# Scratch operations on GpSimd ahead of its convolution step and indirect DMAs, with a small shared scratch tile and removal of dead conditional expressions

A Trainium2 kernel in raw Bass, reviewed for correctness before it was run.

## The reference

~~~python
import numpy as np
import jax
import jax.numpy as jnp
def _softmax(x, axis=-1):
    return jax.nn.softmax(x, axis=axis)
def _gelu(x):
    return jax.nn.gelu(x, approximate=True)
def _silu(x):
    return jax.nn.silu(x)
def _sigmoid(x):
    return jax.nn.sigmoid(x)
def _layernorm(x, axis=-1, eps=1e-05):
    m = jnp.mean(x, axis=axis, keepdims=True)
    v = jnp.var(x, axis=axis, keepdims=True)
    return (x - m) / jnp.sqrt(v + eps)
def _scatter_add(tgt, idx, src, axis=0):
    return tgt.at[idx].add(src)
def _segment_sum(src, seg, n):
    return jax.ops.segment_sum(src, seg, n)
kernel_name = 'mk_recurrent_d2_jaxref_r4_1934f0'
def setup_inputs(seed: int=0):
    np.random.seed(seed)
    _w = jnp.asarray
    def _L0_attn_setup():
        import jax, jax.numpy as jnp
        import numpy as np
        B, T, D_IN, D_OUT, NH = (4, 512, 256, 256, 16)
        HD = D_OUT // NH
        SCALE = 1.0 / float(np.sqrt(HD))
        key = jax.random.key(seed)
        k1, k2, k3 = jax.random.split(key, 3)
        x = jax.random.normal(k1, (B, T, D_IN), dtype=jnp.float32)
        w_qkv = jax.random.normal(k2, (3 * D_OUT, D_IN), dtype=jnp.float32) / np.sqrt(D_IN)
        w_out = jax.random.normal(k3, (D_OUT, D_OUT), dtype=jnp.float32) / np.sqrt(D_OUT)
        return {'x': x, 'w_qkv': w_qkv, 'w_out': w_out}
    _L0_attn_in = _L0_attn_setup()
    def _L0_ffn_setup():
        import jax, jax.numpy as jnp
        import numpy as np
        DIM = 256
        HIDDEN = 768
        SCALE = 1.0 / 127.0
        def _dequant(w_int, dtype):
            return w_int.astype(dtype) * jnp.asarray(SCALE, dtype)
        key = jax.random.key(seed)
        k_x, k_g, k_u, k_d = jax.random.split(key, 4)
        x = jax.random.normal(k_x, (4, 512, DIM), dtype=jnp.float32)
        w_gate = jax.random.randint(k_g, (HIDDEN, DIM), -127, 128, dtype=jnp.int32)
        w_up = jax.random.randint(k_u, (HIDDEN, DIM), -127, 128, dtype=jnp.int32)
        w_down = jax.random.randint(k_d, (DIM, HIDDEN), -127, 128, dtype=jnp.int32)
        return {'x': x, 'w_gate': w_gate, 'w_up': w_up, 'w_down': w_down}
    _L0_ffn_in = _L0_ffn_setup()
    def _L1_attn_setup():
        import jax, jax.numpy as jnp
        import numpy as np
        from jax import lax
        D_MODEL = 256
        SEQ_LEN = 2048
        ORDER = 2
        BATCH = 2
        def _hyena_fwd(x, in_proj_w, in_proj_b, short_w, short_b, fw1, fb1, fw2, fb2, fw3, fb3, out_w, out_b):
            B, L, C = x.shape
            proj = (x @ in_proj_w + in_proj_b).reshape(B, L, C, ORDER + 1)
            v = proj[..., 0]
            x_branches = [proj[..., i] for i in range(1, ORDER + 1)]
            vc = v.transpose(0, 2, 1)
            vc = lax.conv_general_dilated(vc, short_w, window_strides=(1,), padding=((1, 1),), feature_group_count=C, dimension_numbers=('NCH', 'OIH', 'NCH'))
            v = (vc + short_b[None, :, None]).transpose(0, 2, 1)
            pos = jnp.linspace(0.0, 1.0, L, dtype=x.dtype)[:, None]
            h = jax.nn.gelu(pos @ fw1 + fb1, approximate=False)
            h = jax.nn.gelu(h @ fw2 + fb2, approximate=False)
            coefs = (h @ fw3 + fb3).reshape(L, C, ORDER)
            n = 2 * L
            v_fft = jnp.fft.rfft(v, n=n, axis=1)
            output = v
            for i in range(ORDER):
                h_fft = jnp.fft.rfft(coefs[:, :, i], n=n, axis=0)
                conv = jnp.fft.irfft(v_fft * h_fft[None], n=n, axis=1)[:, :L, :]
                output = x_branches[i] * conv
            return output @ out_w + out_b
        key = jax.random.key(seed)
        ks = jax.random.split(key, 16)
        s = 0.02
        return {'x': jax.random.normal(ks[0], (BATCH, SEQ_LEN, D_MODEL), jnp.float32), 'in_proj_w': jax.random.normal(ks[1], (D_MODEL, D_MODEL * (ORDER + 1)), jnp.float32) * s, 'in_proj_b': jax.random.normal(ks[2], (D_MODEL * (ORDER + 1),), jnp.float32) * s, 'short_w': jax.random.normal(ks[3], (D_MODEL, 1, 3), jnp.float32) * 0.5, 'short_b': jax.random.normal(ks[4], (D_MODEL,), jnp.float32) * s, 'fw1': jax.random.normal(ks[5], (1, 64), jnp.float32) * 0.5, 'fb1': jax.random.normal(ks[6], (64,), jnp.float32) * s, 'fw2': jax.random.normal(ks[7], (64, 128), jnp.float32) * 0.1, 'fb2': jax.random.normal(ks[8], (128,), jnp.float32) * s, 'fw3': jax.random.normal(ks[9], (128, D_MODEL * ORDER), jnp.float32) * 0.05, 'fb3': jax.random.normal(ks[10], (D_MODEL * ORDER,), jnp.float32) * s, 'out_w': jax.random.normal(ks[11], (D_MODEL, D_MODEL), jnp.float32) * s, 'out_b': jax.random.normal(ks[12], (D_MODEL,), jnp.float32) * s}
    _L1_attn_in = _L1_attn_setup()
    def _L1_ffn_setup():
        import jax, jax.numpy as jnp
        import numpy as np
        B, S, D, DO = (4, 512, 256, 256)
        E, K = (20, 2)
        key = jax.random.key(seed)
        ks = jax.random.split(key, 6)
        sc_d = 1.0 / np.sqrt(D)
        sc_h = 1.0 / np.sqrt(D // 4)
        return {'x': jax.random.normal(ks[0], (B, S, D), jnp.float32), 'wg1': jax.random.normal(ks[1], (D, D // 4), jnp.float32) * sc_d, 'bg1': jnp.zeros((D // 4,), jnp.float32), 'wg2': jax.random.normal(ks[2], (D // 4, 2 * E), jnp.float32) * sc_h, 'bg2': jnp.zeros((2 * E,), jnp.float32), 'We': jax.random.normal(ks[3], (E, D, DO), jnp.float32) * sc_d, 'be': jnp.zeros((E, DO), jnp.float32)}
    _L1_ffn_in = _L1_ffn_setup()
    _d = {'L0_attn_x': _L0_attn_in['x'], 'L0_attn_w_qkv': _L0_attn_in['w_qkv'], 'L0_attn_w_out': _L0_attn_in['w_out'], 'L0_ffn_w_gate': _L0_ffn_in['w_gate'], 'L0_ffn_w_up': _L0_ffn_in['w_up'], 'L0_ffn_w_down': _L0_ffn_in['w_down'], 'L1_attn_in_proj_w': _L1_attn_in['in_proj_w'], 'L1_attn_in_proj_b': _L1_attn_in['in_proj_b'], 'L1_attn_short_w': _L1_attn_in['short_w'], 'L1_attn_short_b': _L1_attn_in['short_b'], 'L1_attn_fw1': _L1_attn_in['fw1'], 'L1_attn_fb1': _L1_attn_in['fb1'], 'L1_attn_fw2': _L1_attn_in['fw2'], 'L1_attn_fb2': _L1_attn_in['fb2'], 'L1_attn_fw3': _L1_attn_in['fw3'], 'L1_attn_fb3': _L1_attn_in['fb3'], 'L1_attn_out_w': _L1_attn_in['out_w'], 'L1_attn_out_b': _L1_attn_in['out_b'], 'L1_ffn_wg1': _L1_ffn_in['wg1'], 'L1_ffn_bg1': _L1_ffn_in['bg1'], 'L1_ffn_wg2': _L1_ffn_in['wg2'], 'L1_ffn_bg2': _L1_ffn_in['bg2'], 'L1_ffn_We': _L1_ffn_in['We'], 'L1_ffn_be': _L1_ffn_in['be']}
    _x0 = _d['L0_attn_x']
    _d['L0_attn_x'] = jax.random.normal(jax.random.fold_in(jax.random.key(seed), 1), (8, 512, 256), dtype=_x0.dtype)
    del _x0
    return _d
def reference(L0_attn_x, L0_attn_w_qkv, L0_attn_w_out, L0_ffn_w_gate, L0_ffn_w_up, L0_ffn_w_down, L1_attn_in_proj_w, L1_attn_in_proj_b, L1_attn_short_w, L1_attn_short_b, L1_attn_fw1, L1_attn_fb1, L1_attn_fw2, L1_attn_fb2, L1_attn_fw3, L1_attn_fb3, L1_attn_out_w, L1_attn_out_b, L1_ffn_wg1, L1_ffn_bg1, L1_ffn_wg2, L1_ffn_bg2, L1_ffn_We, L1_ffn_be):
    def _L0_attn_ref(x, w_qkv, w_out):
        import jax, jax.numpy as jnp
        import numpy as np
        B, T, D_IN, D_OUT, NH = (4, 512, 256, 256, 16)
        HD = D_OUT // NH
        SCALE = 1.0 / float(np.sqrt(HD))
        b, t, _ = x.shape
        qkv = jnp.einsum('btd,ed->bte', x, w_qkv)
        qkv = qkv.reshape(b, t, 3, NH, HD)
        q, k, v = jnp.moveaxis(qkv, 2, 0)
        scores = jnp.einsum('bqhd,bkhd->bhqk', q, k) * SCALE
        causal_bias = (1.0 - jnp.tril(jnp.ones((t, t), dtype=x.dtype))) * -10000.0
        scores = scores + causal_bias
        attn = jax.nn.softmax(scores, axis=-1)
        out = jnp.einsum('bhqk,bkhd->bqhd', attn, v)
        out = out.reshape(b, t, D_OUT)
        return jnp.einsum('btd,ed->bte', out, w_out)
    def _L0_ffn_ref(x, w_gate, w_up, w_down):
        import jax, jax.numpy as jnp
        import numpy as np
        DIM = 256
        HIDDEN = 768
        SCALE = 1.0 / 127.0
        def _dequant(w_int, dtype):
            return w_int.astype(dtype) * jnp.asarray(SCALE, dtype)
        wg = _dequant(w_gate, x.dtype)
        wu = _dequant(w_up, x.dtype)
        wd = _dequant(w_down, x.dtype)
        gate = jnp.einsum('bsd,hd->bsh', x, wg)
        up = jnp.einsum('bsd,hd->bsh', x, wu)
        h = jax.nn.silu(gate) * up
        return jnp.einsum('bsh,dh->bsd', h, wd)
    def _L1_attn_ref(x, in_proj_w, in_proj_b, short_w, short_b, fw1, fb1, fw2, fb2, fw3, fb3, out_w, out_b):
        import jax, jax.numpy as jnp
        import numpy as np
        from jax import lax
        D_MODEL = 256
        SEQ_LEN = 2048
        ORDER = 2
        BATCH = 2
        def _hyena_fwd(x, in_proj_w, in_proj_b, short_w, short_b, fw1, fb1, fw2, fb2, fw3, fb3, out_w, out_b):
            B, L, C = x.shape
            proj = (x @ in_proj_w + in_proj_b).reshape(B, L, C, ORDER + 1)
            v = proj[..., 0]
            x_branches = [proj[..., i] for i in range(1, ORDER + 1)]
            vc = v.transpose(0, 2, 1)
            vc = lax.conv_general_dilated(vc, short_w, window_strides=(1,), padding=((1, 1),), feature_group_count=C, dimension_numbers=('NCH', 'OIH', 'NCH'))
            v = (vc + short_b[None, :, None]).transpose(0, 2, 1)
            pos = jnp.linspace(0.0, 1.0, L, dtype=x.dtype)[:, None]
            h = jax.nn.gelu(pos @ fw1 + fb1, approximate=False)
            h = jax.nn.gelu(h @ fw2 + fb2, approximate=False)
            coefs = (h @ fw3 + fb3).reshape(L, C, ORDER)
            n = 2 * L
            v_fft = jnp.fft.rfft(v, n=n, axis=1)
            output = v
            for i in range(ORDER):
                h_fft = jnp.fft.rfft(coefs[:, :, i], n=n, axis=0)
                conv = jnp.fft.irfft(v_fft * h_fft[None], n=n, axis=1)[:, :L, :]
                output = x_branches[i] * conv
            return output @ out_w + out_b
        return _hyena_fwd(x, in_proj_w, in_proj_b, short_w, short_b, fw1, fb1, fw2, fb2, fw3, fb3, out_w, out_b)
    def _L1_ffn_ref(x, wg1, bg1, wg2, bg2, We, be):
        import jax, jax.numpy as jnp
        import numpy as np
        B, S, D, DO = (4, 512, 256, 256)
        E, K = (20, 2)
        Bv, Sv, Dv = x.shape
        xf = x.reshape(-1, Dv)
        h = jax.nn.gelu(xf @ wg1 + bg1, approximate=False)
        logits = (xf @ 0.0 + (h @ wg2 + bg2))[:, :E] if False else (h @ wg2 + bg2)[:, :E]
        probs = jax.nn.softmax(logits, axis=-1)
        top_vals, top_idx = jax.lax.top_k(probs, K)
        N = xf.shape[0]
        gates = jnp.zeros((N, E), xf.dtype).at[jnp.arange(N)[:, None], top_idx].set(top_vals)
        def body(y, eb):
            We_e, be_e, g_e = eb
            return (y + g_e[:, None] * (xf @ We_e + be_e), None)
        y0 = jnp.zeros((N, be.shape[-1]), xf.dtype)
        y, _ = jax.lax.scan(body, y0, (We, be, gates.T))
        return y.reshape(Bv, Sv, -1)
    x = L0_attn_x
    xn = _layernorm(x, axis=-1)
    s = _L0_attn_ref(xn, L0_attn_w_qkv, L0_attn_w_out)
    g = _silu(_L0_ffn_ref(xn, L0_ffn_w_gate, L0_ffn_w_up, L0_ffn_w_down))
    x = x + s * g
    xn = _layernorm(x, axis=-1)
    s = _L1_attn_ref(xn, L1_attn_in_proj_w, L1_attn_in_proj_b, L1_attn_short_w, L1_attn_short_b, L1_attn_fw1, L1_attn_fb1, L1_attn_fw2, L1_attn_fb2, L1_attn_fw3, L1_attn_fb3, L1_attn_out_w, L1_attn_out_b)
    g = _silu(_L1_ffn_ref(xn, L1_ffn_wg1, L1_ffn_bg1, L1_ffn_wg2, L1_ffn_bg2, L1_ffn_We, L1_ffn_be))
    x = x + s * g
    return x
_drawn_inputs = setup_inputs
def setup_inputs(seed=0):
    import zlib
    import numpy as np
    out = dict(_drawn_inputs(seed))
    spreads = {'L1_ffn_bg1': (0.0, 0.1), 'L1_ffn_bg2': (0.0, 0.1), 'L1_ffn_be': (0.0, 0.1)}
    factors = {}
    for name, (base, spread) in spreads.items():
        noise = np.random.default_rng([zlib.crc32(name.encode()), seed]).standard_normal(out[name].shape)
        drawn = base * np.exp(spread * noise) if base else spread * noise
        out[name] = jnp.asarray(drawn.astype(out[name].dtype))
    for name, factor in factors.items():
        out[name] = (out[name] * factor).astype(out[name].dtype)
    return out
~~~

## The kernel before

This version passed the check below.

Parts that the change does not touch are left out, as marked.

~~~python
import math
import numpy as np
import concourse.bass as bass
from concourse import mybir
from contextlib import ExitStack
F32 = mybir.dt.float32
F32R = mybir.dt.float32r
F16 = mybir.dt.float16
I32 = mybir.dt.int32
U32 = mybir.dt.uint32
ALU = mybir.AluOpType
ACT = mybir.ActivationFunctionType
AX = mybir.AxisListType
P = 128
B, T, C = 8, 512, 256
NT = T // P
CC = C // P
NH, HD = 16, 16
NG, GH = 4, 4
SCALE = 1.0 / math.sqrt(HD)
FF = 768
NF = FF // P
QSCALE = 1.0 / 127.0
EPS = 1e-5
MASK = -10000.0 / SCALE
KS = 96
HG = 64
NE, TOPK = 20, 2
NBLK = B * T * TOPK // P + NE
FQ = 512
NQ = FQ // P
HI, LO = 0, 1
M0 = 64
PAIRS = ((HI, HI), (HI, LO), (LO, HI))
Q_PARTS, K_PARTS = zip(*PAIRS)
# ... lines 36 to 39 left out
def program(nc, x, wqkvT, woutT, wguT, wdT, wg1, bg1, wg2, bg2, winT, bin_, short, wo2, bo2, fw1, fb1, fw2, fb2,
            fw3, fb3, We, be, ident_c, ramp_c, pos_c, dft_c, idft_c, out):
    x1_rows = nc.dram_tensor("x1_rows", (B, T, C), F32, kind="Internal").ap()
    xn2_rows = nc.dram_tensor("xn2_rows", (B, T, C), F32, kind="Internal").ap()
    xn2T_parts = nc.dram_tensor("xn2T_parts", (B, P, 2, CC, T), F32, kind="Internal").ap()
    qk_parts = nc.dram_tensor("qk_parts", (2, 2, P, 2, T), F32, kind="Internal").ap()
    slots_in = nc.dram_tensor("slots_in", (NBLK * P, C), F32, kind="Internal").ap()
    slots_out = nc.dram_tensor("slots_out", (NBLK * P, C), F32, kind="Internal").ap()
    ctx = ExitStack()
    with ctx:
        sem = lambda name: ctx.enter_context(nc.semaphore(name))
# ... lines 51 to 88 left out
        V = keep("V", [P, NT, NH, 2 * HD])
        G = keep("G", [P, NT, C])
# ... lines 91 to 125 left out
        PS = ctx.enter_context(nc.psum_tensor("PS", [P, 8, T], F32))
# ... lines 127 to 129 left out
        with nc.Block() as block:
            @block.sync
            def _(sp):
                sp.dma_start(st_qkv[:, :, :], wqkvT.rearrange("(c p) n -> p c n", p=P)).then_inc(w_in, 16)
                sp.dma_start(st_out[:, :, :], woutT.rearrange("(c p) n -> p c n", p=P)).then_inc(w_in, 16)
                sp.dma_start(st_g1[:, :, :], wg1.rearrange("(c p) n -> p c n", p=P)).then_inc(w_in, 16)
                sp.dma_start(ident[:, :], ident_c).then_inc(w_in, 16)
                sp.dma_start(st_gu[:, :, :], wguT.rearrange("(c p) n -> p c n", p=P)).then_inc(w_in, 16)
                sp.dma_start(st_d[:, :, :], wdT.rearrange("(c p) n -> p c n", p=P)).then_inc(w_in, 16)
# ... lines 139 to 151 left out
            def _(act):
# ... lines 153 to 155 left out
                act.activation(Wd[:, :, :], st_d[:, :, :], ACT.Copy)
                act.activation(ident16[:, :], ident[:, :], ACT.Copy).then_inc(w_done, 1)
            @block.vector
            def _(dve):
# ... lines 160 to 175 left out
        S = {n: sem("s_" + n) for n in names.split()}
        UNITS = ((3, (0, 1), 512), (3, (2, 3), 512), (2, (0, 1), 384), (2, (2, 3), 384),
                 (1, (0, 1, 2, 3), 256), (0, (0, 1, 2, 3), 128))
        NU = len(UNITS)
        BANK = (4, 6, 2)
        PIECES = (((0, 0, 0),), ((1, 0, 512), (3, 384, 896)), ((2, 0, 1024),))
        WIDTH = (512, 512, 256)
        COL = {0: 0, 1: 512, 2: 1024, 3: 896}
# ... lines 184 to 195 left out
        STACKED = 16 * 7
        def up_to(b):
            return min(b, B) if isinstance(b, int) else b
        with nc.Block() as block:
            @block.sync
            def _(sp):
# ... lines 202 to 235 left out
                def rows_of_maxima(b, g):
                    sp.wait_ge(S["mrow_sb"], NG * b + g + 1)
                    for r in range(2):
                        sp.dma_start(f(qs[M0 + r:M0 + r + 1, GH * g:GH * g + GH, :]),
                                     mrow[GH * r:GH * r + GH, :]).then_inc(S["m_in"], 16)
                def sequence(b, first=False, last=False):
                    if not last:
                        load_x(b + 1)
# ... lines 244 to 268 left out
            def _(pe):
# ... lines 270 to 336 left out
                def route_transposes(b):
                    pe.wait_ge(S["ln2_done"], NT * (b + 1))
                    pe.wait_ge(S["on_sb"], NT * (b + 1))
                    for c in range(CC):
                        for t in range(NT):
                            last = pe.transpose(PS[:, c, P * t:P * t + P], xn2[:, t, P * c:P * c + P],
                                                ident[:, :])
                    last.then_inc(S["t2"], 1)
                def route_hidden(b, mlps):
# ... lines 346 to 355 left out
                def unit(b, g, u):
# ... lines 357 to 362 left out
                    elif u == 1 or (u == 0 and g > 0):
                        if g > 0:
                            if u == 1:
                                pe.wait_ge(S["mrow_sb"], NG * b + g)
                            else:
                                pe.wait_ge(S["maxed"], NU * (NG * b + g))
                    else:
                        pe.wait_ge(S["maxed"], NU * (NG * b + g) + u - 1)
                    qt, heads, keys = UNITS[u]
                    places, _ = scores_of_unit(slot, u)
                    for j, out in zip(heads, places):
                        hd = GH * g + j
                        pe.matmul(out, qs[:, hd, P * qt:P * qt + P], ks[:, hd, 0:keys], start=True, stop=False)
                        last = pe.matmul(out[:, keys - P:keys], ident16[:, :], mask16[:, :], start=False, stop=True)
                    last.then_inc(S["unit"], 1)
                def maxima_as_rows(b, g):
                    slot = 2 * (((NU + 1) * g + NU) % 2)
                    pe.wait_ge(S["m_parts"], NG * b + g + 1)
                    for qt in range(NT):
                        last = pe.matmul(PS[0:2 * GH, slot, P * qt:P * qt + P],
                                         Mparts[:, qt, :, :].rearrange("p r j -> p (r j)"), ident[:, :],
                                         start=True, stop=True)
                    last.then_inc(S["mt"], 1)
# ... lines 386 to 400 left out
                def values(b, g):
                    at_least(pe, S["ot_sb"], NG * b + g)
                    if g == 0:
                        at_least(pe, S["route_sb"], b)
                    pe.wait_ge(S["exped"], 48 * b + 12 * (g + 1))
                    pe.wait_ge(S["masked"], 16 * b + 4 * (g + 1))
# ... lines 407 to 423 left out
                def heads_as_rows(b):
                    for qt in range(NT):
# ... lines 426 to 428 left out
                        for g in range(NG):
                            last = pe.transpose(PS[:, qt, P * g:P * g + P], OT[:, g, P * qt:P * qt + P], ident[:, :])
                        last.then_inc(S["otr"], 1)
                def output_transposes(b):
                    pe.wait_ge(S["on_sb"], NT * (b + 1))
                    for c in range(CC):
                        for t in range(NT):
                            last = pe.transpose(PS[:, 4 + c, P * t:P * t + P], On[:, t, P * c:P * c + P], ident[:, :])
                    last.then_inc(S["ont"], 1)
                def project_out(b):
                    pe.wait_ge(S["ont_hi"], b + 1)
                    pe.wait_ge(S["ont_lo"], b + 1)
                    for t in range(NT):
# ... lines 442 to 444 left out
                        if t % 2:
                            last.then_inc(S["op"], 1)
                def sequence(b, first=False, last=False):
                    project_v(b)
                    gate_up(b, first)
# ... lines 450 to 472 left out
            def _(act):
# ... lines 474 to 477 left out
                def split_qk(b):
                    for m in range(4):
# ... lines 480 to 482 left out
                        act.wait_ge(S["qk_ps"], 4 * b + m + 1)
                        dst = khl if m % 2 else qhl
                        act.activation(dst[:, m // 2, HI, :], PS[:, m % 2, :], ACT.Copy).then_inc(S["qk_hi"], 1)
                def keep_v(b):
# ... lines 487 to 552 left out
                def split_output(b):
# ... lines 554 to 556 left out
                    act.activation(OnT[:, HI, :, :], PS[:, 4:6, :], ACT.Copy).then_inc(S["ont_hi"], 1)
                def sequence(b, first=False, last=False):
                    keep_v(b)
                    gated(b, first)
# ... lines 561 to 579 left out
            def _(dve):
                steps = {"made": 0}
                def norm(b, src, st, m_, ve, rs, dst, var_sem, std_sem, done_sem):
# ... lines 583 to 593 left out
                    for t in range(NT):
                        dve.tensor_scalar(dst[:, t, :], src[:, t, :], m_[:, t, 0:1], rs[:, t:t + 1],
                                          ALU.subtract, ALU.mult).then_inc(S[done_sem], 1)
                def norm_x(b):
                    dve.wait_ge(S["x_in"], 16 * (b + 1))
# ... lines 599 to 610 left out
                def split_qk(b):
                    for m in range(4):
                        dve.wait_ge(S["qk_hi"], 4 * b + m + 1)
                        dst = khl if m % 2 else qhl
                        dve.tensor_tensor(dst[:, m // 2, LO, :], PS[:, m % 2, :], f(dst[:, m // 2, HI, :]),
                                          ALU.subtract).then_inc(S["qk_lo"], 1)
                def gated(b, first, last):
                    for i in range(NF):
# ... lines 619 to 628 left out
                        dve.scalar_tensor_tensor(out=h32[:, i % 2, :], in0=PS[:, bank, :], scalar=QSCALE,
                                                 in1=sil[:, i % 2, :], op0=ALU.mult, op1=ALU.mult
                                                 ).then_inc(S["h32_sb"], 1)
                def route(b):
                    N = 9
# ... lines 634 to 642 left out
                    step(dve.tensor_tensor(lg[:, :, :], logits, bg2b[:, :].unsqueeze(1).to_broadcast([P, NT, NE]),
                                           ALU.add))
                    step(dve.tensor_reduce(out=small[:, 0, :], in_=lg[:, :, :], op=ALU.max, axis=AX.X))
                    dve.tensor_tensor(lg[:, :, :], lg[:, :, :],
                                      small[:, 0, :].unsqueeze(2).to_broadcast([P, NT, NE]),
                                      ALU.subtract).then_inc(S["lg_in"], 1)
                    dve.wait_ge(S["lge_sb"], b + 1)
                    step(dve.tensor_reduce(out=small[:, 1, :], in_=lge[:, :, :], op=ALU.add, axis=AX.X))
                    step(dve.reciprocal(small[:, 2, :], small[:, 1, :]))
                    step(dve.tensor_tensor(lg[:, :, :], lge[:, :, :],
                                           small[:, 2, :].unsqueeze(2).to_broadcast([P, NT, NE]), ALU.mult))
                    dve.memset(idle_v[:, :], 0.0)
                    for t in range(NT):
                        last = dve.max(out=top8[:, t, :], in_=lg[:, t, :])
                    step(last)
                    dve.memset(idle_v[:, :], 0.0)
                    for t in range(NT):
                        last = dve.max_index(out=idx8[:, t, :], in_max=top8[:, t, :], in_values=lg[:, t, :])
                    step(last)
                    step(dve.tensor_copy(gates[:, bass.ds(NT * b, NT), :], top8[:, :, 0:TOPK]), wait=False)
                    step(dve.tensor_copy(chosen[:, bass.ds(NT * b, NT), :], idx8[:, :, 0:TOPK]))
                    dve.engine_nop().then_inc(S["route_sb"], 1) if False else dve.tensor_copy(
                        small[:, 3, :], small[:, 2, :]).then_inc(S["route_sb"], 1)
                    assert made == N
                def maxima(b, g, u):
                    slot = 2 * (((NU + 1) * g + u) % 2)
                    qt, heads, keys = UNITS[u]
                    dve.wait_ge(S["unit"], NU * (NG * b + g) + u + 1)
                    if u == 0 and not (isinstance(b, int) and b == 0 and g == 0):
                        dve.wait_ge(S["m_parts"], NG * b + g)
                    _, all_of = scores_of_unit(slot, u)
                    dve.tensor_reduce(out=Mneg[:, 0, qt, heads[0]:heads[-1] + 1], in_=all_of, op=ALU.max, axis=AX.X,
                                      negate=True).then_inc(S["maxed"], 1)
                def parts_of_maxima(b, g):
                    dve.wait_ge(S["maxed"], NU * (NG * b + g + 1))
                    at_least(dve, S["mt"], NG * b + g)
                    dve.tensor_copy(Mhi[:, :, :], Mneg[:, 0, :, :]).then_inc(S["mhi"], 1)
                    dve.wait_ge(S["mhi"], NG * b + g + 1)
                    dve.tensor_copy(Mparts[:, :, HI, :], f(Mhi[:, :, :]))
                    dve.tensor_tensor(Mparts[:, :, LO, :], Mneg[:, 0, :, :], f(Mhi[:, :, :]), ALU.subtract
                                      ).then_inc(S["m_parts"], 1)
# ... lines 684 to 696 left out
                def normed_heads(b):
                    for qt in range(NT):
# ... lines 699 to 705 left out
                        dve.tensor_tensor(On[:, qt, :].rearrange("p (h d) -> p h d", d=HD), heads[:, :, 0:HD],
                                          rinv[:, qt, :].unsqueeze(2).to_broadcast([P, NH, HD]), ALU.mult
                                          ).then_inc(S["on_sb"], 1)
                def split_output(b):
# ... lines 710 to 712 left out
                def residual(b):
                    for n in range(2):
                        dve.wait_ge(S["op"], 2 * b + n + 1)
                        dve.wait_ge(S["g_sb"], 2 * b + n + 1)
                        part = G[:, 2 * n:2 * n + 2, :].rearrange("p t e -> p (t e)")
                        dve.tensor_tensor(part, PS[:, 6 + n, :], part, ALU.mult).then_inc(S["y_sb"], 1)
                    dve.wait_ge(S["y_sb"], 2 * (b + 1))
                    dve.wait_ge(S["xres_in"], 16 * (b + 1))
                    dve.tensor_tensor(xres[:, :, :], xres[:, :, :], G[:, :, :], ALU.add).then_inc(S["x1_sb"], 1)
                def sequence(b, first=False, last=False):
                    if not first:
                        norm_x1(b - 1)
# ... lines 725 to 747 left out
            def _(pool):
# ... lines 749 to 758 left out
                def masks(b):
                    for g in range(NG):
                        for j in range(GH):
                            pool.wait_ge(S["exped"], 48 * b + 3 * (GH * g + j + 1))
                            pool.tensor_tensor(idle_p[:, GH * g + j:GH * g + j + 1], neghalf[:, 0:1], neghalf[:, 0:1], ALU.mult)
                            p = PT[:, g % 2, j, :]
                            first = p[:, 0:1024].rearrange("p (a k) -> p a k", a=2)[:, :, 0:P]
                            second = p[:, 896:896 + 2 * P].rearrange("p (a k) -> p a k", a=2)
                            for blocks in (first, second):
                                last = pool.affine_select(out=blocks, in_=blocks, compare_op=ALU.is_ge, fill=0.0,
                                                          base=0, pattern=[[0, 2], [1, P]], channel_multiplier=-1)
                            last.then_inc(S["masked"], 1)
                def sequence(b, first=False, last=False):
                    if not first:
                        power(b - 1, veps2, rstd2, "ln2_var", "ln2_std")
                    gated(b, last)
                    masks(b)
                power(0, veps, rstd, "ln_var", "ln_std")
                sequence(0, first=True)
                with pool.Fori(1, B - 1) as b:
                    sequence(b)
                sequence(B - 1, last=True)
                power(B - 1, veps2, rstd2, "ln2_var", "ln2_std")
        cursor[0] = first_free
        pos = keep("pos", [P, B, NT, TOPK], U32)
        block_expert = keep("block_expert", [P, NBLK], I32)
        s2_at = cursor[0]
        s2 = keep("s2", [P, B * NT, C])
        after_shared = cursor[0]
        slotcnt = keep("slotcnt", [P, NBLK])
        Fwd = keep("Fwd", [P, 2, 2, FQ], F32R)
        Inv = keep("Inv", [P, 2, NQ, FQ], F32R)
        HA = keep("HA", [P, 2, 2, C])
        HB = keep("HB", [P, 2, 2, C])
        HN = keep("HN", [P, 2, 2, C])
        Win = keep("Win", [P, 2, CC, 2 * C], F32R)
        Wo2 = keep("Wo2", [P, 2, CC, C], F32R)
        bo2b = keep("bo2b", [P, C])
        binc = keep("binc", [P, 4])
        shortc = keep("shortc", [P, CC, 4])
        xT = keep("xT", [P, 2, CC, T], F32R)
        vt = keep("vt", [P, CC, T + 2])
        x2s = keep("x2s", [P, CC, T])
        cv = keep("cv", [P, 2, CC, T])
        v2 = keep("v2", [P, 2, NT, C], F32R)
# ... lines 804 to 806 left out
        Z = keep("Z", [P, 2, NQ, C])
# ... lines 808 to 835 left out
        NTT = B * NT
        onehot = [nc.alloc_sbuf_tensor_at(f"onehot{k}", [P, NTT, NE], F32, offset=off + 2560 * k) for k in range(2)]
        cnt = nc.alloc_sbuf_tensor_at("cnt", [P, NTT, NE], F32, offset=off + 5120)
        tots = [nc.alloc_sbuf_tensor_at(f"tots{k}", [P, NTT, NE], F32, offset=off + 7680 + 2560 * k) for k in range(3)]
        slot = nc.alloc_sbuf_tensor_at("slot", [P, NTT, NE], F32, offset=off + 15360)
        slotf = nc.alloc_sbuf_tensor_at("slotf", [P, NTT, TOPK], F32, offset=off + 17920)
# ... lines 842 to 859 left out
        with nc.Block() as block:
# ... lines 861 to 929 left out
            def _(dve):
# ... lines 931 to 955 left out
                halves = lambda t: t[:, :, :].rearrange("p (a t) e -> p a t e", a=2)
                step(dve.tensor_copy(halves(tots[0]), tiles(2)))
                step(dve.tensor_copy(tots[1][:, :, :], tots[0][:, :, :]))
                src, dst = 1, 2
                for d in (1, 2, 4, 8, 16):
                    dve.tensor_copy(tots[dst][:, 0:d, :], tots[src][:, 0:d, :])
                    step(dve.tensor_tensor(tots[dst][:, d:, :], tots[src][:, d:, :], tots[src][:, 0:NTT - d, :], ALU.add))
                    src, dst = dst, src
                run = tots[src]
                step(dve.tensor_scalar(peri[:, 0, :], run[:, NTT - 1, :], float(P - 1), None, ALU.add))
                step(dve.tensor_scalar(peri[:, 1, :], peri[:, 0, :], 7, None, ALU.arith_shift_right))
                step(dve.tensor_copy(per[:, 0, :], peri[:, 1, :]))
                step(dve.tensor_copy(per[:, 1, :], per[:, 0, :]))
                a, z = 1, 2
                for d in (1, 2, 4, 8, 16):
                    dve.tensor_copy(per[:, z, 0:d], per[:, a, 0:d])
                    step(dve.tensor_tensor(per[:, z, d:NE], per[:, a, d:NE], per[:, a, 0:NE - d], ALU.add))
                    a, z = z, a
                end = per[:, a, :]
                step(dve.tensor_tensor(per[:, 4, :], end, per[:, 0, :], ALU.subtract))
                step(dve.tensor_scalar(per[:, 5, :], per[:, 4, :], float(P), None, ALU.mult))
                step(dve.tensor_tensor(slot[:, :, :], run[:, :, :], tots[0][:, :, :], ALU.subtract))
                step(dve.tensor_tensor(slot[:, :, :], slot[:, :, :], bc_e(per[:, 5, :], NTT), ALU.add))
                step(dve.tensor_tensor(halves(slot), halves(slot), tiles(0), ALU.add))
                for k in range(TOPK):
                    step(dve.tensor_tensor(onehot[k][:, :, :], onehot[k][:, :, :], slot[:, :, :], ALU.mult))
                    step(dve.tensor_reduce(out=slotf[:, :, k], in_=onehot[k][:, :, :], op=ALU.add, axis=AX.X))
                step(dve.tensor_copy(pos[:, :, :, :].rearrange("p b t k -> p (b t) k"), slotf[:, :, :]))
                step(dve.tensor_tensor(be_cmp[:, :, :], bc_e(end, NBLK),
                                       ramp[:, 0:NBLK].unsqueeze(2).to_broadcast([P, NBLK, NE]), ALU.is_le))
                step(dve.tensor_reduce(out=tots[0][:, 0:1, :].rearrange("p t e -> p (t e)") if False else slotcnt[:, :],
                                       in_=be_cmp[:, :, :], op=ALU.add, axis=AX.X))
                step(dve.tensor_scalar(block_expert[:, :], slotcnt[:, :], float(NE - 1), None, ALU.min))
                dve.wait_ge(h_sb, 6)
                step(dve.tensor_copy(HN[0:1, :, 0, :], HB[0:1, :, 0, :]))
                dve.memset(HB[0:1, :, 0, :], 0.0)
        U = {n: sem("u_" + n) for n in """xT_in xr_in posb_sb sent vx_ps vx_sb conv0 conv tr v2_hi v2_lo vf_ps vf_sb
            dstep pstep z_hi z_lo y_ps o_sb o_hi o_lo s_ps s_sb""".split()}
        ND, NPQ = 13, 7
        with nc.Block() as block:
            @block.sync
            def _(sp):
                with sp.Fori(0, B) as b:
                    sp.wait_ge(U["vx_ps"], 4 * b)
                    sp.dma_start(f(xT[:, :, :, :]), xn2T_parts[b]).then_inc(U["xT_in"], 16)
                    sp.wait_ge(U["sent"], 128 * b)
                    sp.dma_start(xrows[:, :, :], xn2_rows[b].rearrange("(t p) d -> p t d", p=P)
                                 ).then_inc(U["xr_in"], 16)
            @block.tensor
            def _(pe):
# ... lines 1006 to 1012 left out
                with pe.Fori(0, B) as b:
# ... lines 1014 to 1020 left out
                    for t in range(NT):
                        for m in range(CC):
                            o = C * (t % 2) + P * m
                            last = pe.transpose(PS[:, 4 + t // 2, o:o + P], cv[:, 0, m, P * t:P * t + P], ident[:, :])
                    last.then_inc(U["tr"], 1)
                    pe.wait_ge(U["v2_lo"], b + 1)
                    pe.wait_ge(U["vx_sb"], 4 * (b + 1))
# ... lines 1028 to 1030 left out
                    for m in range(CC):
# ... lines 1032 to 1034 left out
                        for c in range(NQ):
                            for i, j in PAIRS:
                                n += 1
                                last = pe.matmul(PS[:, 6 + m, T // 2:T], Zs[:, i, 1, c, P * m:P * m + P],
                                                 Inv[:, j, c, 0:T // 2], start=False, stop=n == 3 * NQ,
                                                 skip_group_check=True)
                        last.then_inc(U["y_ps"], 1)
# ... lines 1042 to 1048 left out
            def _(act):
                with act.Fori(0, B) as b:
                    for m in range(4):
# ... lines 1052 to 1054 left out
                        if m == 2:
                            act.wait_ge(U["o_sb"], 2 * b)
                        dst = vt[:, m, 1:T + 1] if m < 2 else x2s[:, m - 2, :]
                        act.activation(dst, PS[:, m, :], ACT.Identity, bias=binc[:, m:m + 1]).then_inc(U["vx_sb"], 1)
                    act.wait_ge(U["tr"], b + 1)
                    act.wait_ge(U["vf_ps"], 4 * b)
                    act.activation(v2[:, HI, :, :].rearrange("p (a t) c -> p a (t c)", a=2), PS[:, 4:6, :], ACT.Copy
# ... lines 1062 to 1069 left out
                    for z in range(2):
                        act.wait_ge(U["dstep"], ND * b + (6 if z == 0 else ND))
                        if z == 0:
                            act.wait_ge(U["y_ps"], 2 * b)
                        else:
                            act.wait_ge(U["pstep"], NPQ * (b + 1))
                        act.activation(Zs[:, HI, z, :, :], Z[:, z, :, :], ACT.Copy).then_inc(U["z_hi"], 1)
# ... lines 1077 to 1080 left out
            def _(dve):
                with dve.Fori(0, B) as b:
# ... lines 1083 to 1085 left out
                    for k in (1, 2):
                        for m in range(CC):
                            if k == 1:
                                dve.wait_ge(U["conv0"], 2 * b + m + 1)
                                dve.wait_ge(U["tr"], b)
                            else:
                                dve.wait_ge(U["conv"], 4 * b + m + 1)
                            dve.scalar_tensor_tensor(out=cv[:, 2 - k, m, :], in0=vt[:, m, k:k + T],
                                                     scalar=shortc[:, m, k:k + 1],
                                                     in1=cv[:, k - 1, m, :], op0=ALU.mult, op1=ALU.add
                                                     ).then_inc(U["conv"], 1)
                    dve.wait_ge(U["v2_hi"], b + 1)
# ... lines 1098 to 1110 left out
                    tb = lambda t_, h_: flat(t_[:, h_, :, :])
                    mul = lambda n, a_, b_: step(dve.tensor_tensor(tmp[:, n, :], a_, b_, ALU.mult))
                    dve.wait_ge(U["vf_sb"], 4 * b + 2)
                    dve.wait_ge(U["z_lo"], 2 * b)
# ... lines 1115 to 1140 left out
                    for m in range(CC):
                        dve.wait_ge(U["y_ps"], 2 * b + m + 1)
                        if m == 0:
                            dve.wait_ge(U["o_lo"], b)
                        dve.tensor_tensor(o32[:, m, :], PS[:, 6 + m, :], x2s[:, m, :], ALU.mult).then_inc(U["o_sb"], 1)
                    dve.wait_ge(U["o_hi"], b + 1)
                    dve.tensor_tensor(oTs[:, LO, :, :], o32[:, :, :], f(oTs[:, HI, :, :]), ALU.subtract
                                      ).then_inc(U["o_lo"], 1)
                    for n in range(2):
                        dve.wait_ge(U["s_ps"], 2 * b + n + 1)
                        dve.tensor_tensor(s2[:, bass.ds(NT * b + 2 * n, 2), :],
                                          PS[:, 4 + n, :].rearrange("p (t c) -> p t c", t=2),
                                          bo2b[:, :].unsqueeze(1).to_broadcast([P, 2, C]), ALU.add
                                          ).then_inc(U["s_sb"], 1)
            @block.gpsimd
            def _(pool):
                flat = lambda ap: ap.rearrange("p q c -> p (q c)")
                with pool.Fori(0, B) as b:
                    for m in range(CC):
                        pool.wait_ge(U["vx_sb"], 4 * b + m + 1)
                        pool.wait_ge(U["tr"], b)
                        pool.wait_ge(U["conv"], 4 * b)
                        pool.tensor_scalar(cv[:, 0, m, :], vt[:, m, 0:T], shortc[:, m, 0:1], shortc[:, m, 3:4],
                                           ALU.mult, ALU.add).then_inc(U["conv0"], 1)
                    pool.wait_ge(U["xr_in"], 16 * (b + 1))
                    pool.wait_ge(U["posb_sb"], b + 1)
                    for t in range(NT):
                        for k in range(TOPK):
                            pool.indirect_dma_start(slots_in, bass.IndirectOffsetOnAxis(posb[:, t, k:k + 1], axis=0),
                                                    xrows[:, t, :], None).then_inc(U["sent"], 16)
                    made = 0
                    def step(ins):
                        nonlocal made
                        made += 1
                        ins.then_inc(U["pstep"], 1)
                    pool.wait_ge(U["vf_sb"], 4 * b + 4)
                    pool.wait_ge(U["z_lo"], 2 * b)
                    mul = lambda n, a_, b_: step(pool.tensor_tensor(tmq[:, n, :], flat(a_), flat(b_), ALU.mult))
                    mul(0, Vf[:, 0, 0:2, :], HB[:, 1, :, :])
                    mul(1, Vf[:, 0, 2:4, :], HN[:, 1, :, :])
                    mul(2, Vf[:, 1, 0:2, :], HB[:, 0, :, :])
                    mul(3, Vf[:, 1, 2:4, :], HN[:, 0, :, :])
                    pool.wait_ge(U["pstep"], NPQ * b + 2)
                    step(pool.tensor_tensor(tmq[:, 0, :], tmq[:, 0, :], tmq[:, 1, :], ALU.add))
                    pool.wait_ge(U["pstep"], NPQ * b + 4)
# ... lines 1186 to 1213 left out
            @block.vector
            def _(dve):
                for n in range(2):
                    for c in range(CC):
                        dve.wait_ge(e_hi, CC * n + c + 1)
                        o = slice(2560 * n, 2560 * n + 2560)
                        dve.tensor_tensor(Wes[:, LO, c, o], st_we[:, c, :], f(Wes[:, HI, c, o]), ALU.subtract
                                          ).then_inc(e_lo, 1)
        W = {n: sem("e_" + n + "_of") for n in "tr hi lo out kept".split()}
        xb_in = [sem(f"xb_in{u}") for u in range(4)]
        yb_out = [sem(f"yb_out{u}") for u in range(4)]
        NI = NBLK // 4
        with nc.Block() as block:
            @block.sync
            def _(sp):
                rows = lambda ap, j: ap.rearrange("(j p) d -> j p d", p=P)[j]
                with sp.Fori(0, NI) as i:
                    for u in range(4):
                        sp.wait_ge(W["tr"], 4 * i + u - 3 if False else 4 * i)
                        sp.dma_start(xb[:, u, :], rows(slots_in, 4 * i + u)).then_inc(xb_in[u], 16)
                    for u in range(4):
                        sp.wait_ge(W["kept"], 4 * i + u + 1)
                        sp.dma_start(rows(slots_out, 4 * i + u), yb[:, u, :]).then_inc(yb_out[u], 16)
                for u in range(4):
                    sp.wait_ge(yb_out[u], 16 * NI)
            @block.tensor
            def _(pe):
                with pe.Fori(0, NI) as i:
                    experts = [pe.value_load(block_expert[0:1, bass.ds(4 * i + u, 1)], min_val=0, max_val=NE - 1)
                               for u in range(4)]
                    def turn(u):
                        pe.wait_ge(xb_in[u], 16 * (i + 1))
                        pe.wait_ge(W["lo"], 4 * i)
                        for c in range(CC):
                            last = pe.transpose(PS[:, u, P * c:P * c + P], xb[:, u, P * c:P * c + P], ident[:, :])
                        last.then_inc(W["tr"], 1)
                    def expert(u):
                        pe.wait_ge(W["lo"], 4 * i + u + 1)
# ... lines 1252 to 1265 left out
            def _(act):
                with act.Fori(0, NI) as i:
                    for u in range(4):
                        act.wait_ge(W["tr"], 4 * i + u + 1)
                        act.wait_ge(W["out"], 4 * i)
                        act.activation(xbT[:, u, HI, :, :].rearrange("p c k -> p (c k)"), PS[:, u, 0:C], ACT.Copy
# ... lines 1272 to 1296 left out
        x1b = keep("x1b", [P, NT, C])
        posc = keep("posc", [P, NT, TOPK], U32)
        gb = keep("gb", [P, NT, TOPK])
        X = {n: sem("x_" + n) for n in "x1_in posc_sb gb_sb got acc_sb acc2_sb sg_sb prod out_sb stored".split()}
        with nc.Block() as block:
            @block.sync
            def _(sp):
                with sp.Fori(0, B) as b:
                    sp.wait_ge(X["out_sb"], b)
                    sp.dma_start(x1b[:, :, :], x1_rows[b].rearrange("(t p) d -> p t d", p=P)).then_inc(X["x1_in"], 16)
                    sp.wait_ge(X["out_sb"], b + 1)
                    sp.dma_start(out[b].rearrange("(t p) d -> p t d", p=P), sg[:, :, :]).then_inc(X["stored"], 16)
                sp.wait_ge(X["stored"], 16 * B)
            @block.gpsimd
            def _(pool):
                with pool.Fori(0, B) as b:
                    pool.wait_ge(X["posc_sb"], b + 1)
                    pool.wait_ge(X["acc2_sb"], b)
                    for k in range(TOPK):
                        for t in range(NT):
                            pool.indirect_dma_start(yg[:, k, t, :], None, slots_out,
                                                    bass.IndirectOffsetOnAxis(posc[:, t, k:k + 1], axis=0)
                                                    ).then_inc(X["got"], 16)
                pool.wait_ge(X["got"], 128 * B)
            @block.vector
            def _(dve):
                with dve.Fori(0, B) as b:
                    dve.wait_ge(X["got"], 128 * b)
                    dve.tensor_copy(posc[:, :, :], pos[:, bass.ds(b, 1), :, :].rearrange("p o t k -> p (o t) k")
                                    ).then_inc(X["posc_sb"], 1)
                    dve.wait_ge(X["acc2_sb"], b)
                    dve.tensor_copy(gb[:, :, :], gates[:, bass.ds(NT * b, NT), :]).then_inc(X["gb_sb"], 1)
                    dve.wait_ge(X["gb_sb"], b + 1)
                    dve.wait_ge(X["got"], 128 * (b + 1))
                    for t in range(NT):
                        last = dve.tensor_scalar(acc[:, t, :], yg[:, 0, t, :], gb[:, t, 0:1], None, ALU.mult)
                    last.then_inc(X["acc_sb"], 1)
                    dve.wait_ge(X["acc_sb"], b + 1)
                    dve.wait_ge(X["sg_sb"], b)
                    for t in range(NT):
                        last = dve.scalar_tensor_tensor(out=acc2[:, t, :], in0=yg[:, 1, t, :], scalar=gb[:, t, 1:2],
                                                        in1=acc[:, t, :], op0=ALU.mult, op1=ALU.add)
                    last.then_inc(X["acc2_sb"], 1)
                    dve.wait_ge(X["sg_sb"], b + 1)
                    dve.tensor_tensor(acc[:, :, :], sg[:, :, :], s2[:, bass.ds(NT * b, NT), :], ALU.mult
                                      ).then_inc(X["prod"], 1)
                    dve.wait_ge(X["prod"], b + 1)
# ... lines 1344 to 1366 left out
def kernel(**inputs):
# ... lines 1368 to 1391 left out
    arrays = {name: np.ascontiguousarray(v) for name, v in arrays.items()}
    nc = bacc.Bacc("TRN2", target_bir_lowering=False, num_devices=1)
    args = {name: nc.dram_tensor(name, v.shape, mybir.dt.from_np(v.dtype), kind="ExternalInput").ap()
            for name, v in arrays.items()}
    args["out"] = nc.dram_tensor("out", (B, T, C), F32, kind="ExternalOutput").ap()
# ... lines 1397 to 1399 left out
~~~

## The change

The change puts a tiny `tensor_tensor` between GpSimd's semaphore waits and the work that follows them: the first convolution tap, the indirect scatter of rows into `slots_in`, and the indirect gather from `slots_out`. This repeats what `masks` already does with `idle_p`. The results go to a new four-column tile `idle_q`, fed from a column of the resident identity matrix. Three expressions of the form `... if False else ...` are reduced to the branch that was always taken.

~~~diff
--- before.py
+++ after.py
@@ -660,10 +660,9 @@
                         last = dve.max_index(out=idx8[:, t, :], in_max=top8[:, t, :], in_values=lg[:, t, :])
                     step(last)
                     step(dve.tensor_copy(gates[:, bass.ds(NT * b, NT), :], top8[:, :, 0:TOPK]), wait=False)
                     step(dve.tensor_copy(chosen[:, bass.ds(NT * b, NT), :], idx8[:, :, 0:TOPK]))
-                    dve.engine_nop().then_inc(S["route_sb"], 1) if False else dve.tensor_copy(
-                        small[:, 3, :], small[:, 2, :]).then_inc(S["route_sb"], 1)
+                    dve.tensor_copy(small[:, 3, :], small[:, 2, :]).then_inc(S["route_sb"], 1)
                     assert made == N
                 def maxima(b, g, u):
                     slot = 2 * (((NU + 1) * g + u) % 2)
                     qt, heads, keys = UNITS[u]
@@ -781,8 +780,10 @@
                 power(B - 1, veps2, rstd2, "ln2_var", "ln2_std")
         cursor[0] = first_free
         pos = keep("pos", [P, B, NT, TOPK], U32)
         block_expert = keep("block_expert", [P, NBLK], I32)
+        idle_q = keep("idle_q", [P, 4])
+        ramp_col = ident[:, 0:1]
         s2_at = cursor[0]
         s2 = keep("s2", [P, B * NT, C])
         after_shared = cursor[0]
         slotcnt = keep("slotcnt", [P, NBLK])
@@ -982,9 +983,9 @@
                     step(dve.tensor_reduce(out=slotf[:, :, k], in_=onehot[k][:, :, :], op=ALU.add, axis=AX.X))
                 step(dve.tensor_copy(pos[:, :, :, :].rearrange("p b t k -> p (b t) k"), slotf[:, :, :]))
                 step(dve.tensor_tensor(be_cmp[:, :, :], bc_e(end, NBLK),
                                        ramp[:, 0:NBLK].unsqueeze(2).to_broadcast([P, NBLK, NE]), ALU.is_le))
-                step(dve.tensor_reduce(out=tots[0][:, 0:1, :].rearrange("p t e -> p (t e)") if False else slotcnt[:, :],
+                step(dve.tensor_reduce(out=slotcnt[:, :],
                                        in_=be_cmp[:, :, :], op=ALU.add, axis=AX.X))
                 step(dve.tensor_scalar(block_expert[:, :], slotcnt[:, :], float(NE - 1), None, ALU.min))
                 dve.wait_ge(h_sb, 6)
                 step(dve.tensor_copy(HN[0:1, :, 0, :], HB[0:1, :, 0, :]))
@@ -1159,12 +1160,14 @@
                     for m in range(CC):
                         pool.wait_ge(U["vx_sb"], 4 * b + m + 1)
                         pool.wait_ge(U["tr"], b)
                         pool.wait_ge(U["conv"], 4 * b)
+                        pool.tensor_tensor(idle_q[:, m:m + 1], ramp_col[:, :], ramp_col[:, :], ALU.mult)
                         pool.tensor_scalar(cv[:, 0, m, :], vt[:, m, 0:T], shortc[:, m, 0:1], shortc[:, m, 3:4],
                                            ALU.mult, ALU.add).then_inc(U["conv0"], 1)
                     pool.wait_ge(U["xr_in"], 16 * (b + 1))
                     pool.wait_ge(U["posb_sb"], b + 1)
+                    pool.tensor_tensor(idle_q[:, 2:3], ramp_col[:, :], ramp_col[:, :], ALU.mult)
                     for t in range(NT):
                         for k in range(TOPK):
                             pool.indirect_dma_start(slots_in, bass.IndirectOffsetOnAxis(posb[:, t, k:k + 1], axis=0),
                                                     xrows[:, t, :], None).then_inc(U["sent"], 16)
@@ -1228,9 +1231,9 @@
             def _(sp):
                 rows = lambda ap, j: ap.rearrange("(j p) d -> j p d", p=P)[j]
                 with sp.Fori(0, NI) as i:
                     for u in range(4):
-                        sp.wait_ge(W["tr"], 4 * i + u - 3 if False else 4 * i)
+                        sp.wait_ge(W["tr"], 4 * i)
                         sp.dma_start(xb[:, u, :], rows(slots_in, 4 * i + u)).then_inc(xb_in[u], 16)
                     for u in range(4):
                         sp.wait_ge(W["kept"], 4 * i + u + 1)
                         sp.dma_start(rows(slots_out, 4 * i + u), yb[:, u, :]).then_inc(yb_out[u], 16)
@@ -1311,8 +1314,9 @@
             def _(pool):
                 with pool.Fori(0, B) as b:
                     pool.wait_ge(X["posc_sb"], b + 1)
                     pool.wait_ge(X["acc2_sb"], b)
+                    pool.tensor_tensor(idle_q[:, 3:4], ramp_col[:, :], ramp_col[:, :], ALU.mult)
                     for k in range(TOPK):
                         for t in range(NT):
                             pool.indirect_dma_start(yg[:, k, t, :], None, slots_out,
                                                     bass.IndirectOffsetOnAxis(posc[:, t, k:k + 1], axis=0)
~~~

## The check

The check is the build for the chip, then a run in the instruction-level simulator with its race detector on. The run must end, and the outputs must be finite and agree with the reference within bounds. The ways it can end:

A. it passes
B. a data race: two accesses to the same memory (SBUF, PSUM or DRAM) that nothing orders, a PSUM bank conflict among them
C. a semaphore race: a wait that different increments can meet, or an increment or clear that is not ordered with a wait and can change what the wait sees
D. deadlock or hang: instructions wait on each other for ever, whether the build finds the cycle, the simulator stops, or the run times out
E. NaN or inf turns up in an output or on the way
F. wrong values: finite, but they differ from the reference by more than the check allows
G. a read of memory that was never written or still holds another tile's data, or an access out of bounds
H. the build refuses the kernel: no space, an operand or instruction that the hardware rules do not allow, or a check of the builder such as low-precision accumulation
I. the chip stops the program with an error

## The review, before the run

**Dead-branch removal.** All three edits leave the emitted program unchanged.
- `route` always issued the `tensor_copy` into `small[:, 3, :]` with the `route_sb` increment.
- The reduction always wrote `slotcnt`.
- The load loop always waited for `4 * i`.

No count changes there.

**Semaphore counts.** The new instructions carry no `then_inc`, and no wait is added or moved. `conv0` still gains 2 a trip, `sent` 128, `pstep` 7 and `got` 128. Deadlock and semaphore races have no new source.

**Input.** `ramp_col = ident[:, 0:1]` is read by GpSimd in the second half of the program. `ident` is loaded once in the first block, and the PE still transposes with it in the convolution and expert blocks. It therefore lies outside the region reset by `cursor[0] = first_free`. No visible code rewrites it, and concurrent PE reads are harmless. It holds 0 and 1, so the products are finite. Slicing an AP again as `ramp_col[:, :]` matches `p = PT[:, g % 2, j, :]` followed by `p[:, 0:1024]`.

**Operands.** Shapes are `[P, 1]` throughout, in SBUF, in the same call form as the `idle_p` line. No PSUM operand reaches GpSimd.

**Placement.** `idle_q` is 16 bytes per partition, between `block_expert` and `s2_at`. It lies below `s2_at` and `after_shared`, so a cursor reset to either leaves it alone. The bytes belonged to the first phase, and block boundaries separate that phase from the first write. `s2` and everything after it shift by at least 16 bytes, and fp32 alignment holds. Overflow would need a later phase already within a few bytes of its limit. The omitted allocations leave a little doubt.

**Values.** Nothing reads `idle_q`, so no output can depend on it.

**Races on `idle_q`.** GpSimd is the only writer, so the question is each column against itself in the next trip.
- Columns 0 and 1: the following `tensor_scalar` increments `conv0`. DVE waits for it and raises `conv` by 4 a trip. GpSimd waits `U["conv"], 4 * b` before the next write, so the trips are ordered. The two `m` values use different columns.
- Column 2: later GpSimd operations raise `pstep`, and `pool.wait_ge(U["pstep"], NPQ * b + 2)` waits on them in the same trip. Their completion covers the earlier write, so this is ordered.
- Column 3, in the combine block: the write is followed only by eight indirect DMAs. The next trip waits for `posc_sb` and `acc2_sb`, which follow from `got`. The chain therefore runs through DMA completion, and no GpSimd compute instruction signals after the write. A strict detector need not take a DMA's completion as proof that the preceding compute write finished.

What remains for column 3 is a write after a write by one engine, to the same four bytes of each partition, with the same value. The Trainium skill's "GPSIMD Engine Reference" says each Q7 core owns fixed partitions and goes on to the next instruction after its own share. The same core thus performs both writes in order. The hazard that page describes is a read of partitions another core wrote, and there is no read here. Whether the detector demands a semaphore for this pair is not settled by the visible code. The distinct `idle_p` columns and the self-wait on `m_parts` before `Mneg` is overwritten suggest caution about same-engine hazards.

**Existing data around the DMAs.** The added operations touch neither `posb`, `xrows`, `posc` nor `yg`. The DMAs still follow the same waits in GpSimd program order, and the DVE's wait for `got` is unchanged.

**Least trusted place:** `pool.tensor_tensor(idle_q[:, 3:4], ...)` in the combine loop, rewritten eight times with only DMAs between.

Chances: A 0.60, B 0.29, C 0.01, D 0.02, E 0.01, F 0.02, G 0.02, H 0.03, I 0.00.

Forecast: A.

## The result

The version failed with a data race.

~~~text
RaceCondition: Single-core race (core 0)
WRITE(idle_q_4362) without proper synchronization with prior op WRITE(idle_q_4362) which is Pool instruction #624, but this WRITE is only synchronized with Pool instructions through #623.
Prior Instruction I-5663 :  PL TensorTensor wait:S[x_acc2_sb]>=R[Pool_Pool___fori_5654_i_snap_5657] out=[dt.float32@idle_q_4362_set+3:[[4, 128], [1, 1]]] in=[dt.float32@ident_49_set:[[128, 128], [1, 1]], dt.float32@ident_49_set:[[128, 128], [1, 1]]] op=AluOpType.mult 
Current Instruction I-5663 :  PL TensorTensor wait:S[x_acc2_sb]>=R[Pool_Pool___fori_5654_i_snap_5657] out=[dt.float32@idle_q_4362_set+3:[[4, 128], [1, 1]]] in=[dt.float32@ident_49_set:[[128, 128], [1, 1]], dt.float32@ident_49_set:[[128, 128], [1, 1]]] op=AluOpType.mult 
~~~

## The repair

A later version passed the same check. Against the failing version:

~~~diff
--- before.py
+++ after.py
@@ -1294,34 +1294,36 @@
                     keep_out(3)
         cursor[0] = after_shared
         yg = keep("yg", [P, TOPK, NT, C])
         acc = keep("acc", [P, NT, C])
         acc2 = keep("acc2", [P, NT, C])
         sg = keep("sg", [P, NT, C])
         x1b = keep("x1b", [P, NT, C])
         posc = keep("posc", [P, NT, TOPK], U32)
         gb = keep("gb", [P, NT, TOPK])
-        X = {n: sem("x_" + n) for n in "x1_in posc_sb gb_sb got acc_sb acc2_sb sg_sb prod out_sb stored".split()}
+        X = {n: sem("x_" + n) for n in "idle x1_in posc_sb gb_sb got acc_sb acc2_sb sg_sb prod out_sb stored".split()}
         with nc.Block() as block:
             @block.sync
             def _(sp):
                 with sp.Fori(0, B) as b:
                     sp.wait_ge(X["out_sb"], b)
                     sp.dma_start(x1b[:, :, :], x1_rows[b].rearrange("(t p) d -> p t d", p=P)).then_inc(X["x1_in"], 16)
                     sp.wait_ge(X["out_sb"], b + 1)
                     sp.dma_start(out[b].rearrange("(t p) d -> p t d", p=P), sg[:, :, :]).then_inc(X["stored"], 16)
                 sp.wait_ge(X["stored"], 16 * B)
             @block.gpsimd
             def _(pool):
                 with pool.Fori(0, B) as b:
                     pool.wait_ge(X["posc_sb"], b + 1)
                     pool.wait_ge(X["acc2_sb"], b)
-                    pool.tensor_tensor(idle_q[:, 3:4], ramp_col[:, :], ramp_col[:, :], ALU.mult)
+                    pool.wait_ge(X["idle"], b)
+                    pool.tensor_tensor(idle_q[:, 3:4], ramp_col[:, :], ramp_col[:, :], ALU.mult
+                                       ).then_inc(X["idle"], 1)
                     for k in range(TOPK):
                         for t in range(NT):
                             pool.indirect_dma_start(yg[:, k, t, :], None, slots_out,
                                                     bass.IndirectOffsetOnAxis(posc[:, t, k:k + 1], axis=0)
                                                     ).then_inc(X["got"], 16)
                 pool.wait_ge(X["got"], 128 * B)
             @block.vector
             def _(dve):
                 with dve.Fori(0, B) as b:
~~~

## Which parts matter

Each of these was run through the same check:

- only the part of the repair at lines 1303 to 1303 (from `X = {n: sem("x_" + n) for n in "x1_in posc_sb gb_sb got acc_sb acc2_sb`) of the failing version: failed with a data race, as before

## Why

The fault is one line added to GpSimd's loop in the last block:

`pool.tensor_tensor(idle_q[:, 3:4], ramp_col[:, :], ramp_col[:, :], ALU.mult)`

It writes the same column of `idle_q` in each of the eight trips and carries no `then_inc`. The only Pool work after it in the trip is eight indirect DMAs, whose increments go to `got`.

**The chain from one trip to the next:**
1. In trip b GpSimd issues the write, then issues the eight DMAs.
2. The DMAs raise `got` by 8 × 16 = 128.
3. DVE passes `dve.wait_ge(X["got"], 128 * (b + 1))` and later raises `acc2_sb`.
4. GpSimd passes `pool.wait_ge(X["acc2_sb"], b)` in the next trip and writes column 3 again.

Every link reports that a DMA or a DVE instruction has finished. None reports that the Pool write has finished, because issuing a DMA after it does not say so. The other wait, `pool.wait_ge(X["posc_sb"], b + 1)`, rests on the same `got`.

The tool message says this. Prior and current instruction are both I-5663, the output is `idle_q_4362_set+3`, and the wait printed on it is `S[x_acc2_sb]`. The earlier write is Pool instruction #624, and the later one is synchronized only through #623, so the known completions stop one instruction short. The message does not name the trips.

**The other three columns.** Columns 0 and 1 are followed by a `tensor_scalar` that raises `conv0`. DVE waits for it and raises `conv`, and GpSimd waits for `U["conv"], 4 * b`. Column 2 is followed by Pool operations that raise `pstep`, which GpSimd waits for in the same trip. In both cases a later Pool compute instruction signals, and the wait on it also covers the earlier write. The repair leaves these lines as they are and the repaired version passes, so they are not at fault.

**The repair.** It adds a semaphore `idle`, puts `.then_inc(X["idle"], 1)` on the write and `pool.wait_ge(X["idle"], b)` before it. Only this write raises `idle`, once a trip. A value of b therefore means that the writes of trips 0 to b − 1 have all completed, and trip 0 waits for 0 and passes at once. This is a real ordering on completion, so it cures the fault and does not merely hide it.

The part run decides about the declaration: with only `X = {n: sem("x_" + n) ...` changed, the race stays as before. The declaration merely supplies the name; the wait and the increment do the work. Neither was tried alone. By the arithmetic, the wait alone would stop at b = 1 on a count that never rises, and the increment alone would be observed by nobody (both not run).

The three removed `if False else` expressions, the place of `idle_q` and the choice of `ident` as input have nothing to do with it: the repair touches none of them.

The evidence does not settle whether giving each trip its own column would also pass (not run). Nor does it show what the scratch operation gains in this block.

## On a chip

Probably only the checker objects: every trip writes the same squares of one `ident` column, and no code shown reads `idle_q`, so either order leaves the same bytes and no output depends on them. The Trainium skill's "GPSIMD Engine Reference" places its hazard between consecutive Pool instructions where one reads partitions another core wrote, and here each core rewrites its own. This rests on the code and that page; no run on a chip is shown.

## The review in hindsight

The review found the line, the column and the missing link, gave B 0.29 and still forecast A. Its trace was right: "The chain therefore runs through DMA completion, and no GpSimd compute instruction signals after the write."

What came next was true but beside the check: "What remains for column 3 is a write after a write by one engine, to the same four bytes of each partition, with the same value." From the skill page it then argued that "The same core thus performs both writes in order." That answers whether the chip would go wrong. The check asks whether some semaphore orders the two accesses, and equal values or one shared engine do not supply that. The review said the visible code did not settle whether the detector demands a semaphore for this pair. The wrong step was to lean, without support, towards program order on one engine satisfying it.

The surrounding code spoke against it. In the same block DVE waits on its own counter with `dve.wait_ge(X["acc2_sb"], b)` before it overwrites `gb`, and on `acc_sb` before it reads `acc`. In the convolution block GpSimd waits on its own `pstep` between dependent steps. The review cited the `m_parts` self-wait as grounds for caution, yet did not let it decide. Columns 0 to 2 were cleared correctly, and the repaired run bears that out.

## What to carry to other kernels

When an instruction that writes a fixed address is added to a loop, follow that address into the next trip and look for a semaphore raised by that instruction, or by a later compute instruction of the same engine, that the next write waits for, directly or through other engines. The completion of a DMA issued after it did not count as its completion here. A scratch result that nobody reads is still a write to the race detector, even with the same engine and the same value. Declaring a semaphore orders nothing by itself: check that something raises it on the write's completion and that the next write depends on a wait for it.
